# A change to a kernel

A Trainium2 kernel in raw Bass. Each change is traced through the code before it is run; then its result is given, and at the end why.

## The inputs

From the reference program:

~~~python
kernel_name = 'mk_seq_postln_d1_jaxref_r8_452bc5'
~~~

The reference program's inputs, by name, type and shape:

~~~text
L0_attn_x: float32 [4, 1024, 128]
L0_attn_delta: float32 [128, 2, 1]
L0_attn_alpha: float32 [128, 2, 1]
L0_attn_beta: float32 [128, 2, 1]
L0_attn_gamma: float32 [128, 2]
L0_attn_omega: float32 [128]
L0_ffn_router_w: float32 [8, 128]
L0_ffn_router_b: float32 [8]
L0_ffn_w1: float32 [8, 512, 128]
L0_ffn_b1: float32 [8, 512]
L0_ffn_w2: float32 [8, 128, 512]
L0_ffn_b2: float32 [8, 128]
L0_ffn_ln_w: float32 [128]
L0_ffn_ln_b: float32 [128]
~~~

## The kernel

This version passes the check below.

~~~python
import math
from contextlib import ExitStack
import concourse.bass as bass
from concourse import mybir
f32 = mybir.dt.float32
f32r = mybir.dt.float32r
bf16 = mybir.dt.bfloat16
i32 = mybir.dt.int32
ALU = mybir.AluOpType
ACT = mybir.ActivationFunctionType
AX = mybir.AxisListType
P = 128
BATCH, SEQ, D = 4, 1024, 128
T = BATCH * SEQ
E, FF, TOP = 8, 512, 2
FC = FF // P
CH = 2 * P
NCH = T // CH
NT = T // P
CB = SEQ // CH
SCALE = math.sqrt(0.5)
LN_EPS, FFN_EPS = 1e-5, 1e-12
BIG = 3.0e38
GROUPS = [4, 8, 14, 6]
G = len(GROUPS)
T0 = [sum(GROUPS[:g]) for g in range(G + 1)]
SLOTS = [TOP * m + E - 1 for m in GROUPS]
N0 = [sum(SLOTS[:g]) for g in range(G + 1)]
NS = N0[G]
PAIRS = NS // 2
assert T0[G] == NT and NS % 2 == 0 and all(m % 2 == 0 for m in GROUPS)
SCHEDULE = [
    ("A", 0, 2), ("R", 0), ("A", 2, 4), ("R", 1),
    ("AC", 0, 7, 6), ("R", 2), ("AC", 7, 3, 13), ("R", 3),
    ("C", 10, 2), ("DC", 12, 2, 0), ("C", 14, 8), ("DC", 22, 4, 2), ("C", 26, 13), ("DC", 39, 7, 6),
    ("D", 13, 3),
]
POOL = [("a", 0), ("a", 1), ("S", 0, 0, 8)] + [("a", a) for a in range(2, 6)]
for _k in range(5):
    POOL += [("S", 1, 3 * _k, 3), ("a", 6 + _k)]
POOL += [("S", 1, 15, 1), ("a", 11), ("a", 12)]
for _k in range(3):
    POOL += [("S", 2, 3 * _k, 3), ("a", 13 + _k)]
POOL += [("S", 2, 9, 19), ("g", 0), ("g", 1), ("1", 0), ("2", 0), ("1", 1), ("S", 3, 0, 12)]
POOL += [("g", 2), ("g", 3), ("2", 1), ("1", 2), ("g", 4), ("2", 2), ("1", 3), ("g", 5), ("2", 3), ("1", 4),
         ("2", 4), ("1", 5)]
POOL += [("g", 6), ("g", 7), ("2", 5), ("1", 6)]
for _d in range(7, 13):
    POOL += ([("g", _d + 1)] if _d < 12 else []) + [("2", _d - 1), ("1", _d)]
POOL += [("g", 13), ("2", 12), ("1", 13), ("g", 14), ("2", 13), ("1", 14), ("g", 15), ("2", 14), ("1", 15), ("2", 15)]
PREP_DVE = 12
def at_least(eng, sem, value):
    if not (isinstance(value, int) and value <= 0):
        eng.wait_ge(sem, value)
def repeat(eng, lo, hi, body):
    if hi - lo <= 1:
        for i in range(lo, hi):
            body(i)
    else:
        with eng.Fori(lo, hi) as i:
            body(i)
def segment(eng, n, body, last_apart=False, first=1):
    for i in range(first):
        body(i)
    hi = n - 1 if last_apart and n > 1 else n
    repeat(eng, first, hi, body)
    if hi < n:
        body(n - 1)
def ema_moe_kernel(nc, xT, prm, rows, rwT, w1T, w2T, b1, b2, out):
    xs_dram = nc.dram_tensor("slots_in", [NS * P, D], f32).ap()
    y_dram = nc.dram_tensor("slots_out", [NS * P, D], f32).ap()
    bias_dram = nc.dram_tensor("bias_parts", [3, E * FF + E * D], bf16).ap()
    ctx = ExitStack()
    with ctx:
        def sb(name, shape, dt=f32):
            return ctx.enter_context(nc.sbuf_tensor(name, shape, dt))
        def sem(name):
            return ctx.enter_context(nc.semaphore(name))
        x_sb = sb("x_sb", [P, T])
        x2 = sb("x2", [P, NT, D])
        w1h, w1l = sb("w1h", [P, E * FF], f32r), sb("w1l", [P, E * FF], f32r)
        w2 = sb("w2", [P, E * FF])
        yg = sb("yg", [P, NCH, 2 * TOP, D])
        stage = yg[:, :, :, :].rearrange("p a b c -> p (a b c)")
        bias = sb("bias", [P, E * FF + E * D], bf16)
        bcol = sb("bcol", [P, 40])
        bpart = sb("bpart", [P, 3, 40], bf16)
        prm_sb = sb("prm_sb", [P, 9])
        row_sb = sb("row_sb", [P, E + 2 * D])
        rb, lnw, lnb = row_sb[:, 0:E], row_sb[:, E:E + D], row_sb[:, E + D:E + 2 * D]
        rw_sb, rwc = sb("rw_sb", [P, E]), sb("rwc", [P, E])
        zeros = sb("zeros", [P, 8 * D])
        ident, centre = sb("ident", [P, P]), sb("centre", [P, P])
        ones, before = sb("ones", [P, P], bf16), sb("before", [P, P], bf16)
        power = sb("power", [P, 2])
        pa, q, cf, om = sb("pa", [P, 4]), sb("q", [P, 2]), sb("cf", [P, 2]), sb("om", [P, 1])
        keep = sb("keep", [P, NCH + 1])
        carry = sb("carry", [P, 2])
        h = sb("h", [P, 2, CH])
        t1, t2, v, th, p, s = (sb(n, [P, CH]) for n in ("t1", "t2", "v", "th", "p", "s"))
        st_a, mv_a, ve_a, rs_a = sb("st_a", [P, 2, 6]), sb("mv_a", [P, 2, 2]), sb("ve_a", [P, 2]), sb("rs_a", [P, 2])
        M = max(GROUPS)
        logit = sb("logit", [P, NT, E])
        oh = [sb("oh1", [P, M, E]), sb("oh2", [P, M, E])]
        ra, rk = sb("ra", [P, M, E]), sb("rk", [P, M, E])
        rm = [sb("rm1", [P, M]), sb("rm2", [P, M])]
        rkm, rd, rth = sb("rkm", [P, M]), sb("rd", [P, M]), sb("rth", [P, M])
        both = sb("both", [P, M, E], bf16)
        tot, inc = sb("tot", [P, E, M]), sb("inc", [P, E, M])
        nti, ends, base = sb("nti", [P, E]), sb("ends", [P, E]), sb("base", [P, E])
        fill = sb("fill", [P, E, M])
        spos = sb("spos", [P, M, E])
        slotf = sb("slotf", [P, TOP, M])
        slots = sb("slots", [P, TOP, NT], i32)
        wts = sb("wts", [P, TOP, NT])
        rev = sb("rev", [P, E])
        k128 = sb("k128", [P, M])
        restart = {m: sb(f"restart{m}", [P, E * m]) for m in sorted(set(GROUPS))}
        JM = max(SLOTS)
        jidx, ecmp, esum = sb("jidx", [1, JM]), sb("ecmp", [1, JM, E]), sb("esum", [1, JM])
        eid = sb("eid", [1, NS], i32)
        xs = sb("xs", [P, 2, D])
        xh, xl = sb("xh", [P, 2 * P], f32r), sb("xl", [P, 2 * P], f32r)
        g = [sb(f"g{k}", [P, FF]) for k in range(2)]
        gt = [sb(f"gt{k}", [P, FF]) for k in range(2)]
        y_sb = sb("y_sb", [P, 2, D])
        z, zn, u = sb("z", [P, 2, D]), sb("zn", [P, 2, D]), sb("u", [P, 2, D])
        o_sb = sb("o_sb", [P, 2, D])
        st_d = [sb(f"st_d{k}", [P, 2, 6]) for k in range(2)]
        mv_d = [sb(f"mv_d{k}", [P, 2, 2]) for k in range(2)]
        ve_d = [sb(f"ve_d{k}", [P, 2]) for k in range(2)]
        rs_d = [sb(f"rs_d{k}", [P, 2]) for k in range(2)]
        def pb(name):
            return ctx.enter_context(nc.psum_tensor(name, [P, 512], f32))
        bank_a, bank_x = pb("bank_a"), pb("bank_x")
        bank_z = [pb(f"bank_z{k}") for k in range(2)]
        bank_g = [pb(f"bank_g{k}") for k in range(2)]
        bank_y = [pb(f"bank_y{k}") for k in range(2)]
        pace = sb("pace", [P, 1])
        stok = bank_a[:, 0:CH]
        raw = bank_a[:, CH:CH + 2 * E]
        prm_in, row_in, rw_in, b_in = sem("prm_in"), sem("row_in"), sem("rw_in"), sem("b_in")
        x_in = [sem(f"x_in{k}") for k in range(4)]
        w_in = [sem(f"w_in{k}") for k in range(4)]
        bias_out, bias_back, cleared = sem("bias_out"), sem("bias_back"), sem("cleared")
        const = sem("const")
        pa_tanh = sem("pa_tanh")
        prep = sem("prep")
        rwc_ps = sem("rwc_ps")
        whigh, wlow = sem("whigh"), sem("wlow")
        h1_ready, h2_ready, carry_ready = sem("h1_ready"), sem("h2_ready"), sem("carry_ready")
        t1_ready, t2_ready, v_ready, th_ready = sem("t1_ready"), sem("t2_ready"), sem("v_ready"), sem("th_ready")
        p_ready, s_ready, stok_ready = sem("p_ready"), sem("s_ready"), sem("stok_ready")
        st_ready, mv_ready, ve_ready, rs_ready = sem("st_ready"), sem("mv_ready"), sem("ve_ready"), sem("rs_ready")
        x2_ready = sem("x2_ready")
        route = sem("route")
        both_ready, counted, rd_ready, rth_ready = sem("both_ready"), sem("counted"), sem("rd_ready"), sem("rth_ready")
        slots_ready = sem("slots_ready")
        scattered = [sem(f"scattered{k}") for k in range(G)]
        xs_in, xsT_ready, xh_ready, xl_ready = sem("xs_in"), sem("xsT_ready"), sem("xh_ready"), sem("xl_ready")
        z_ready, g_ready, gT_ready = sem("z_ready"), sem("g_ready"), sem("gT_ready")
        gt_ready, y_ready, y_moved = sem("gt_ready"), sem("y_ready"), sem("y_moved")
        y_out = sem("y_out")
        gathering = [sem(f"gathering{k}") for k in range(2)]
        gathered = sem("gathered")
        za_ready, z_done, dst_ready = sem("za_ready"), sem("z_done"), sem("dst_ready")
        dmv_ready, var1_ready, rs1_ready = sem("dmv_ready"), sem("var1_ready"), sem("rs1_ready")
        zn_ready, zw_ready, ub_ready, u_ready = sem("zn_ready"), sem("zw_ready"), sem("ub_ready"), sem("u_ready")
        dst2_ready, dmv2_ready = sem("dst2_ready"), sem("dmv2_ready")
        var2_ready, rs2_ready, o_ready, o_out = sem("var2_ready"), sem("rs2_ready"), sem("o_ready"), sem("o_out")
        block = ctx.enter_context(nc.Block())
        @block.sync
        def _(sp):
            sp.dma_start(prm_sb[:], prm).then_inc(prm_in, 16)
            XP = T // 4
            sp.dma_start(x_sb[:, 0:XP], xT[:, 0:XP]).then_inc(x_in[0], 16)
            sp.dma_start(rw_sb[:], rwT).then_inc(rw_in, 16)
            sp.dma_start(row_sb[:], rows.to_broadcast([P, E + 2 * D])).then_inc(row_in, 16)
            sp.dma_start(bcol[:, 0:32], b1).then_inc(b_in, 16)
            sp.dma_start(bcol[:, 32:40], b2).then_inc(b_in, 16)
            sp.wait_ge(const, 1)
            for n in range(0, NS, 8):
                k = min(8, NS - n)
                sp.dma_start(xs_dram[n * P:(n + k) * P, :].rearrange("(p r) d -> p (r d)", p=P),
                             zeros[:, 0:k * D]).then_inc(cleared, 16)
                if n == 8:
                    sp.dma_start(x_sb[:, XP:2 * XP], xT[:, XP:2 * XP]).then_inc(x_in[1], 16)
                    for k in range(4):
                        cols = slice(k * 2048, (k + 1) * 2048)
                        if k < 2:
                            sp.dma_start(stage[:, cols], w1T[:, cols]).then_inc(w_in[k], 16)
                        else:
                            cols = slice((k - 2) * 2048, (k - 1) * 2048)
                            sp.dma_start(w2[:, cols], w2T[:, cols]).then_inc(w_in[k], 16)
                    for k in range(2, 4):
                        sp.dma_start(x_sb[:, k * XP:(k + 1) * XP], xT[:, k * XP:(k + 1) * XP]).then_inc(x_in[k], 16)
                    sp.wait_ge(prep, PREP_DVE)
                    for r in range(3):
                        sp.dma_start(bias_dram[r, 0:E * FF].rearrange("(p c) -> p c", p=P),
                                     bpart[:, r, 0:32]).then_inc(bias_out, 16)
                        sp.dma_start(bias_dram[r, E * FF:].rearrange("(p c) -> p c", p=P),
                                     bpart[:, r, 32:40]).then_inc(bias_out, 16)
                    sp.wait_ge(bias_out, 6 * 16)
                    sp.wait_ge(const, 2)
                    sp.dma_start(bias[0:3, :], bias_dram).then_inc(bias_back, 16)
            def load(b):
                at_least(sp, xsT_ready, b)
                sp.dma_start(xs[:], xs_dram[bass.ds(b * 2 * P, 2 * P), :].rearrange("(k p) d -> p k d", p=P))\
                    .then_inc(xs_in, 16)
            def store_y(b):
                sp.wait_ge(y_moved, 2 * b + 2)
                sp.dma_start(y_dram[bass.ds(b * 2 * P, 2 * P), :].rearrange("(k p) d -> p k d", p=P), y_sb[:])\
                    .then_inc(y_out, 16)
            def store_o(d):
                sp.wait_ge(o_ready, d + 1)
                sp.dma_start(out[bass.ds(d * CH, CH), :].rearrange("(k p) d -> p k d", p=P), o_sb[:])\
                    .then_inc(o_out, 16)
            def group_wait(b):
                for k in range(G):
                    if N0[k] // 2 == b:
                        sp.wait_ge(scattered[k], 16 * TOP * GROUPS[k])
            first_of = [N0[k] // 2 for k in range(G)]
            def pairs(b0, n, d0=None):
                at = b0
                while at < b0 + n:
                    if at + 2 in first_of and at + 2 < PAIRS:
                        group_wait(at + 2)
                    end = at + 1
                    while end < b0 + n and end + 2 not in first_of and (end + 2 < PAIRS) == (at + 2 < PAIRS) \
                            and at >= 1 and (d0 != 0 or at >= b0 + 2):
                        end += 1
                    def body(b, at=at):
                        if at + 2 < PAIRS:
                            load(b + 2)
                        if at >= 1:
                            store_y(b - 1)
                        if d0 is not None and not (d0 == 0 and at < b0 + 2):
                            store_o(b - b0 + d0 - 2)
                    repeat(sp, at, end, body)
                    at = end
            group_wait(0)
            load(0)
            load(1)
            for seg in SCHEDULE:
                if seg[0] in ("C", "AC"):
                    pairs(seg[1], seg[2])
                elif seg[0] == "DC":
                    _, b0, n, d0 = seg
                    pairs(b0, n, d0)
                    if b0 + n == PAIRS:
                        store_y(PAIRS - 1)
                elif seg[0] == "D":
                    repeat(sp, seg[1] - 2, NCH, store_o)
            sp.wait_ge(o_out, 16 * NCH)
        @block.gpsimd
        def _(pool):
            pool.memset(zeros[:], 0.0).then_inc(const, 1)
            pool.memset(bias[:].bitcast(f32), 0.0).then_inc(const, 1)
            pool.memset(ident[:], 0.0).then_inc(const, 1)
            pool.memset(ones[:], 1.0).then_inc(const, 1)
            pool.wait_ge(const, 4)
            pool.affine_select(out=ident[:], in_=ident[:], compare_op=ALU.not_equal, fill=1.0, base=0,
                               pattern=[[-1, P]], channel_multiplier=1).then_inc(const, 1)
            pool.affine_select(out=before[:], in_=ones[:], compare_op=ALU.is_gt, fill=0.0, base=0,
                               pattern=[[1, P]], channel_multiplier=-1).then_inc(const, 1)
            pool.memset(power[:], -0.5).then_inc(const, 1)
            imprecise = dict(channel_multiplier=0, allow_small_or_imprecise_dtypes=True)
            pool.iota(rev[:], pattern=[[-1, E]], base=E, **imprecise).then_inc(const, 1)
            pool.iota(k128[:], pattern=[[P, M]], base=0, **imprecise).then_inc(const, 1)
            pool.iota(jidx[:], pattern=[[1, JM]], base=0, **imprecise).then_inc(const, 1)
            def scatter(gr, k0, n):
                if k0 == 0:
                    pool.wait_ge(slots_ready, gr + 1)
                    if gr == 0:
                        pool.wait_ge(cleared, 16 * -(-NS // 8))
                for k in range(k0, k0 + n):
                    t, top = T0[gr] + k // TOP, k % TOP
                    pool.indirect_dma_start(
                        out=xs_dram, out_offset=bass.IndirectOffsetOnAxis(ap=slots[:, top, t:t + 1], axis=0),
                        in_=x2[:, t, :], in_offset=None, bounds_check=NS * P - 1, oob_is_err=False,
                    ).then_inc(scattered[gr], 16)
            def gather(d):
                written = next(N0[gr + 1] * P for gr in range(G) if 2 * d < T0[gr + 1])
                for gr in range(G):
                    if 2 * d == T0[gr]:
                        pool.wait_ge(y_out, 16 * ((N0[gr + 1] - 1) // 2 + 1))
                if d >= 2:
                    pool.wait_ge(gathering[d % 2], 64 * (d // 2))
                for k in range(2):
                    for top in range(TOP):
                        pool.indirect_dma_start(
                            out=yg[:, d, 2 * k + top, :], out_offset=None, in_=y_dram[0:written, :],
                            in_offset=bass.IndirectOffsetOnAxis(ap=slots[:, top, 2 * d + k:2 * d + k + 1], axis=0),
                            bounds_check=written - 1, oob_is_err=False,
                        ).then_inc(gathering[d % 2], 16)
            for item in POOL:
                kind, d = item[0], item[1]
                if kind == "a":
                    pool.wait_ge(ve_ready, d + 1)
                    pool.tensor_tensor(rs_a[:], ve_a[:], power[:], ALU.pow).then_inc(rs_ready, 1)
                elif kind == "S":
                    scatter(*item[1:])
                elif kind == "g":
                    gather(d)
                elif kind == "1":
                    pool.wait_ge(gathering[d % 2], 64 * (d // 2 + 1))
                    pool.engine_nop().then_inc(gathered, 1)
                    pool.wait_ge(var1_ready, d + 1)
                    pool.tensor_tensor(rs_d[0][:], ve_d[0][:], power[:], ALU.pow).then_inc(rs1_ready, 1)
                else:
                    pool.wait_ge(var2_ready, d + 1)
                    pool.tensor_tensor(rs_d[1][:], ve_d[1][:], power[:], ALU.pow).then_inc(rs2_ready, 1)
        @block.scalar
        def _(act):
            act.wait_ge(prm_in, 16)
            act.activation(pa[:], prm_sb[:, 0:4], ACT.Tanh, scale=0.5).then_inc(pa_tanh, 1)
            def split_high():
                for k in range(2):
                    cols = slice(k * 2048, (k + 1) * 2048)
                    act.wait_ge(w_in[k], 16)
                    act.activation(w1h[:, cols], stage[:, cols], ACT.Copy).then_inc(whigh, 1)
            def scale_h1(a):
                act.wait_ge(h1_ready, a + 1)
                if isinstance(a, int) and a == 0:
                    act.wait_ge(prep, 6)
                else:
                    act.wait_ge(t2_ready, a)
                act.activation(t1[:], h[:, 0, :], ACT.Copy, scale=cf[:, 0:1]).then_inc(t1_ready, 1)
            def tanh_v(a):
                act.wait_ge(v_ready, a + 1)
                at_least(act, p_ready, a)
                act.activation(th[:], v[:], ACT.Tanh).then_inc(th_ready, 1)
            def high_x(b):
                act.wait_ge(xsT_ready, b + 1)
                act.activation(xh[:], bank_x[:, 0:2 * P], ACT.Copy).then_inc(xh_ready, 1)
            def gelu(n, k):
                act.wait_ge(z_ready, n + 1)
                act.activation(g[k][:], bank_z[k][:], ACT.Gelu).then_inc(g_ready, 1)
            def move_g(n, k):
                act.wait_ge(gT_ready, n + 1)
                act.activation(gt[k][:], bank_g[k][:], ACT.Copy).then_inc(gt_ready, 1)
            def move_y(n, k, first=False):
                act.wait_ge(y_ready, n + 1)
                if k == 0 and not first:
                    act.wait_ge(y_out, 8 * n)
                act.activation(y_sb[:, k, :], bank_y[k][:, 0:D], ACT.Copy).then_inc(y_moved, 1)
            def pair(b, a=None):
                first, last = isinstance(b, int) and b == 0, isinstance(b, int) and b == PAIRS - 1
                if a is not None:
                    scale_h1(a)
                gelu(2 * b, 0)
                if not first:
                    move_g(2 * b - 1, 1)
                if a is not None:
                    tanh_v(a)
                if not last:
                    high_x(b + 1)
                gelu(2 * b + 1, 1)
                move_g(2 * b, 0)
                if not first:
                    move_y(2 * b - 2, 0, first=isinstance(b, int) and b == 1)
                    move_y(2 * b - 1, 1)
            groups_routed = 0
            for seg in SCHEDULE:
                kind = seg[0]
                if kind == "A":
                    repeat(act, seg[1], seg[1] + 1, lambda a: (scale_h1(a), tanh_v(a)))
                    repeat(act, seg[1] + 1, seg[1] + seg[2], lambda a: (scale_h1(a), tanh_v(a)))
                elif kind == "R":
                    gr = seg[1]
                    act.wait_ge(rd_ready, gr + 1)
                    act.activation(rth[:, 0:GROUPS[gr]], rd[:, 0:GROUPS[gr]], ACT.Tanh, scale=0.5)\
                        .then_inc(rth_ready, 1)
                    if gr == 0:
                        split_high()
                    if gr == 1:
                        high_x(0)
                elif kind == "AC":
                    _, b0, n, a0 = seg
                    segment(act, n, lambda i, b0=b0, a0=a0: pair(b0 + i, a0 + i), first=2 if b0 == 0 else 1)
                elif kind == "C":
                    segment(act, seg[2], lambda i, b0=seg[1]: pair(b0 + i), seg[1] + seg[2] == PAIRS)
                elif kind == "DC":
                    _, b0, n, d0 = seg
                    segment(act, n, lambda i, b0=b0: pair(b0 + i), b0 + n == PAIRS)
                    if b0 + n == PAIRS:
                        move_g(NS - 1, 1)
                        move_y(NS - 2, 0)
                        move_y(NS - 1, 1)
        @block.tensor
        def _(pe):
            pe.wait_ge(prep, 7)
            pe.wait_ge(rw_in, 16)
            pe.matmul(bank_a[:, 0:E], centre[:], rw_sb[:], start=True, stop=True).then_inc(rwc_ps, 1)
            pe.wait_ge(prep, 8)
            def turn_s(a):
                pe.wait_ge(s_ready, a + 1)
                at_least(pe, x2_ready, a)
                for k in range(2):
                    pe.transpose(stok[:, k * P:(k + 1) * P], s[:, k * P:(k + 1) * P], ident[:])
                for k in range(2):
                    last = pe.matmul(raw[:, k * E:(k + 1) * E], s[:, k * P:(k + 1) * P], rwc[:], start=True, stop=True)
                last.then_inc(stok_ready, 1)
            def turn_x(b):
                pe.wait_ge(xs_in, 16 * (b + 1))
                at_least(pe, xl_ready, b)
                for k in range(2):
                    last = pe.transpose(bank_x[:, k * P:(k + 1) * P], xs[:, k, :], ident[:])
                last.then_inc(xsT_ready, 1)
            def expert(n):
                return pe.value_load(eid[0:1, bass.ds(n, 1)], min_val=0, max_val=E - 1)
            def up(b, k):
                e = expert(2 * b + k)
                cols = bass.ds(e * FF, FF)
                if k == 0:
                    pe.wait_ge(xl_ready, b + 1)
                at_least(pe, g_ready, 2 * b + k - 1)
                xhk, xlk = xh[:, k * P:(k + 1) * P], xl[:, k * P:(k + 1) * P]
                zb = bank_z[k][:]
                pe.matmul(zb, xhk, w1h[:, cols], start=True, stop=False)
                pe.matmul(zb, xhk, w1l[:, cols], start=False, stop=False)
                pe.matmul(zb, xlk, w1h[:, cols], start=False, stop=False)
                pe.matmul(zb, ones[:], bias[:, cols], start=False, stop=True).then_inc(z_ready, 1)
            def turn_g(n, k):
                pe.wait_ge(g_ready, n + 1)
                at_least(pe, gt_ready, n - 1)
                for c in range(FC):
                    last = pe.transpose(bank_g[k][:, c * P:(c + 1) * P], g[k][:, c * P:(c + 1) * P], ident[:])
                last.then_inc(gT_ready, 1)
            def down(n, k):
                e = expert(n)
                pe.wait_ge(gt_ready, n + 1)
                at_least(pe, y_moved, n - 1)
                yb = bank_y[k][:, 0:D]
                for c in range(FC):
                    pe.matmul(yb, gt[k][:, c * P:(c + 1) * P], w2[:, bass.ds(e * FF + c * P, P)],
                              start=(c == 0), stop=False)
                pe.matmul(yb, ones[:], bias[:, bass.ds(e * D + E * FF, D)], start=False, stop=True)\
                    .then_inc(y_ready, 1)
            def pair(b, a=None):
                first, last = isinstance(b, int) and b == 0, isinstance(b, int) and b == PAIRS - 1
                up(b, 0)
                if not first:
                    turn_g(2 * b - 1, 1)
                    down(2 * b - 2, 0)
                up(b, 1)
                if not last:
                    turn_x(b + 1)
                turn_g(2 * b, 0)
                if not first:
                    down(2 * b - 1, 1)
                if a is not None:
                    turn_s(a)
            for seg in SCHEDULE:
                kind = seg[0]
                if kind == "A":
                    segment(pe, seg[2], lambda i, a0=seg[1]: turn_s(a0 + i))
                elif kind == "R":
                    gr = seg[1]
                    m = GROUPS[gr]
                    pe.wait_ge(both_ready, gr + 1)
                    pe.wait_ge(x2_ready, T0[gr + 1] // 2)
                    mm = both[:].rearrange("p t e -> p (t e)")[:, 0:m * E]
                    pe.matmul(bank_a[:, 0:m * E], before[:], mm, start=True, stop=True)
                    pe.matmul(bank_a[:, P:P + m * E], ones[:], mm, start=True, stop=True).then_inc(counted, 1)
                    pe.wait_ge(slots_ready, gr + 1)
                    if gr == 1:
                        turn_x(0)
                        pe.wait_ge(wlow, 2)
                        for k in range(2, 4):
                            pe.wait_ge(w_in[k], 16)
                        pe.wait_ge(bias_back, 16)
                elif kind == "AC":
                    _, b0, n, a0 = seg
                    segment(pe, n, lambda i, b0=b0, a0=a0: pair(b0 + i, a0 + i), first=2 if b0 == 0 else 1)
                elif kind == "C":
                    segment(pe, seg[2], lambda i, b0=seg[1]: pair(b0 + i), seg[1] + seg[2] == PAIRS)
                elif kind == "DC":
                    _, b0, n, d0 = seg
                    segment(pe, n, lambda i, b0=b0: pair(b0 + i), b0 + n == PAIRS)
                    if b0 + n == PAIRS:
                        turn_g(NS - 1, 1)
                        down(NS - 2, 0)
                        down(NS - 1, 1)
        @block.vector
        def _(dve):
            steps = [0]
            def prepared(ins):
                ins.then_inc(prep, 1)
                steps[0] += 1
            dve.memset(carry[:], 0.0).then_inc(carry_ready, 1)
            dve.memset(keep[:], 1.0).then_inc(route, 1)
            for m in restart:
                dve.memset(restart[m][:], 1.0).then_inc(route, 1)
            ROUTE0 = 1 + len(restart)
            dve.wait_ge(route, ROUTE0)
            dve.memset(keep[:, 0:NCH + 1:CB], 0.0).then_inc(route, 1)
            for m in restart:
                dve.memset(restart[m][:, 0:E * m:m], 0.0).then_inc(route, 1)
            ROUTE0 = 2 * ROUTE0
            rc = [ROUTE0]
            def link(ins):
                rc[0] += 1
                ins.then_inc(route, 1)
                dve.wait_ge(route, rc[0])
            dve.wait_ge(pa_tanh, 1)
            prepared(dve.tensor_scalar(pa[:], pa[:], 0.5, 0.5, ALU.mult, ALU.add))
            dve.wait_ge(prep, 1)
            prepared(dve.tensor_tensor(q[:], pa[:, 0:2], pa[:, 2:4], ALU.mult))
            prepared(dve.tensor_tensor(cf[:], pa[:, 0:2], prm_sb[:, 4:6], ALU.mult))
            dve.wait_ge(prep, 3)
            prepared(dve.tensor_scalar(q[:], q[:], -1.0, 1.0, ALU.mult, ALU.add))
            prepared(dve.tensor_scalar(om[:], prm_sb[:, 8:9], 0.5, None, ALU.mult))
            prepared(dve.scalar_tensor_tensor(cf[:], cf[:], 0.5 * SCALE, prm_sb[:, 6:8], ALU.mult, ALU.mult))
            dve.wait_ge(const, 10)
            prepared(dve.tensor_scalar(centre[:], ident[:], -1.0 / D, None, ALU.add))
            dve.wait_ge(rwc_ps, 1)
            prepared(dve.tensor_copy(rwc[:], bank_a[:, 0:E]))
            dve.wait_ge(b_in, 32)
            prepared(dve.tensor_copy(bpart[:, 0, :], bcol[:]))
            dve.wait_ge(prep, 9)
            prepared(dve.tensor_tensor(bcol[:], bcol[:], bpart[:, 0, :], ALU.subtract))
            dve.wait_ge(prep, 10)
            prepared(dve.tensor_copy(bpart[:, 1, :], bcol[:]))
            dve.wait_ge(prep, 11)
            prepared(dve.tensor_tensor(bpart[:, 2, :], bcol[:], bpart[:, 1, :], ALU.subtract))
            dve.wait_ge(prep, PREP_DVE)
            assert steps[0] == PREP_DVE
            def mix_1(a):
                xc = x_sb[:, bass.ds(a * CH, CH)]
                dve.wait_ge(carry_ready, a + 1)
                for n, ready in ((0, h1_ready), (1, h2_ready)):
                    dve.tensor_tensor_scan(h[:, n, :], q[:, n:n + 1].to_broadcast([P, CH]), xc,
                                           carry[:, n:n + 1], ALU.mult, ALU.add).then_inc(ready, 1)
                dve.wait_ge(h2_ready, a + 1)
                dve.tensor_tensor(carry[:], h[:, :, CH - 1], keep[:, bass.ds(a + 1, 1)].to_broadcast([P, 2]),
                                  ALU.mult).then_inc(carry_ready, 1)
                dve.wait_ge(t1_ready, a + 1)
                dve.scalar_tensor_tensor(t2[:], h[:, 1, :], cf[:, 1:2], t1[:], ALU.mult, ALU.add)\
                    .then_inc(t2_ready, 1)
                dve.wait_ge(t2_ready, a + 1)
                dve.scalar_tensor_tensor(v[:], xc, om[:, 0:1], t2[:], ALU.mult, ALU.add).then_inc(v_ready, 1)
            def mix_2(a):
                xc = x_sb[:, bass.ds(a * CH, CH)]
                dve.wait_ge(th_ready, a + 1)
                dve.scalar_tensor_tensor(p[:], th[:], 1.0, v[:], ALU.add, ALU.mult).then_inc(p_ready, 1)
                dve.wait_ge(p_ready, a + 1)
                dve.tensor_tensor(s[:], p[:], xc, ALU.add).then_inc(s_ready, 1)
            def mix_3(a):
                dve.wait_ge(stok_ready, a + 1)
                for k in range(2):
                    last = dve.bn_stats(st_a[:, k, :], stok[:, k * P:(k + 1) * P])
                last.then_inc(st_ready, 1)
                dve.wait_ge(st_ready, a + 1)
                dve.memset(pace[:], 0.0)
                for k in range(2):
                    last = dve.bn_aggr(mv_a[:, k, :], st_a[:, k, :])
                last.then_inc(mv_ready, 1)
                dve.wait_ge(mv_ready, a + 1)
                dve.tensor_scalar(ve_a[:], mv_a[:, :, 1], LN_EPS, None, ALU.add).then_inc(ve_ready, 1)
            def mix_4(a):
                dve.wait_ge(rs_ready, a + 1)
                for k in range(2):
                    dve.tensor_scalar(logit[:, bass.ds(2 * a + k, 1), :].rearrange("p a e -> p (a e)"),
                                      raw[:, k * E:(k + 1) * E], rs_a[:, k:k + 1], None, ALU.mult)
                for k in range(2):
                    last = dve.tensor_scalar(x2[:, bass.ds(2 * a + k, 1), :].rearrange("p a e -> p (a e)"),
                                             stok[:, k * P:(k + 1) * P], mv_a[:, k, 0:1], rs_a[:, k:k + 1],
                                             ALU.subtract, ALU.mult)
                last.then_inc(x2_ready, 1)
            def route_group(gr):
                m, t0 = GROUPS[gr], T0[gr]
                full = [P, m, E]
                lg = logit[:, t0:t0 + m, :]
                o1, o2, wa, wk = (x[:, 0:m, :] for x in (oh[0], oh[1], ra, rk))
                revb = rev[:, :].rearrange("p (a e) -> p a e", a=1).to_broadcast(full)
                def over_e(x):
                    return x[:, 0:m].rearrange("p (t a) -> p t a", a=1).to_broadcast(full)
                def first_max(src, mx, o):
                    link(dve.tensor_reduce(mx[:, 0:m], src, AX.X, ALU.max))
                    link(dve.tensor_tensor(wk, src, over_e(mx), ALU.is_equal))
                    link(dve.tensor_tensor(wk, wk, revb, ALU.mult))
                    link(dve.tensor_reduce(rkm[:, 0:m], wk, AX.X, ALU.max))
                    link(dve.tensor_tensor(o, wk, over_e(rkm), ALU.is_equal))
                if gr == 0:
                    dve.wait_ge(row_in, 16)
                dve.wait_ge(x2_ready, (t0 + m) // 2)
                link(dve.tensor_tensor(lg, lg, rb.rearrange("p (a e) -> p a e", a=1).to_broadcast(full), ALU.add))
                first_max(lg, rm[0], o1)
                link(dve.tensor_scalar(wa, o1, -BIG, 0.5 * BIG, ALU.mult, ALU.add))
                link(dve.tensor_tensor(wa, wa, lg, ALU.min))
                first_max(wa, rm[1], o2)
                dve.tensor_tensor(rd[:, 0:m], rm[0][:, 0:m], rm[1][:, 0:m], ALU.subtract).then_inc(rd_ready, 1)
                dve.tensor_tensor(both[:, 0:m, :], o1, o2, ALU.add).then_inc(both_ready, 1)
                dve.wait_ge(counted, gr + 1)
                pos = bank_a[:, 0:m * E].rearrange("p (t e) -> p t e", e=E)
                totp = bank_a[:, P:P + m * E].rearrange("p (t e) -> p e t", e=E)
                totg = tot[:].rearrange("p e t -> p (e t)")[:, 0:E * m]
                incg = inc[:].rearrange("p e t -> p (e t)")[:, 0:E * m]
                tot3, inc3 = (x.rearrange("p (e t) -> p e t", t=m) for x in (totg, incg))
                link(dve.tensor_copy(tot3, totp))
                link(dve.tensor_tensor_scan(incg, restart[m][:], totg, 0.0, ALU.mult, ALU.add))
                fill3 = fill[:].rearrange("p e t -> p (e t)")[:, 0:E * m].rearrange("p (e t) -> p e t", t=m)
                link(dve.tensor_tensor(fill3, inc3[:, :, m - 1:m].to_broadcast([P, E, m]),
                                       k128[:, 0:m].rearrange("p (a t) -> p a t", a=1).to_broadcast([P, E, m]),
                                       ALU.is_gt))
                link(dve.tensor_reduce(nti[:], fill3, AX.X, ALU.add))
                link(dve.tensor_tensor_scan(ends[:], ones_e, nti[:], 0.0, ALU.mult, ALU.add))
                link(dve.tensor_tensor(base[:], ends[:], nti[:], ALU.subtract))
                link(dve.tensor_scalar(base[:], base[:], float(P), float(N0[gr] * P), ALU.mult, ALU.add))
                link(dve.tensor_tensor(inc3, inc3, tot3, ALU.subtract))
                link(dve.tensor_tensor(inc3, inc3, base[:].rearrange("p (e a) -> p e a", a=1)
                                       .to_broadcast([P, E, m]), ALU.add))
                link(dve.tensor_tensor(spos[:, 0:m, :], pos, inc3.rearrange("p e t -> p t e"), ALU.add))
                for k, o in enumerate((o1, o2)):
                    link(dve.tensor_tensor(wk, o, spos[:, 0:m, :], ALU.mult))
                    link(dve.tensor_reduce(slotf[:, k, 0:m], wk, AX.X, ALU.add))
                J = SLOTS[gr]
                link(dve.tensor_tensor(ecmp[0:1, 0:J, :],
                                       ends[0:1, :].rearrange("p (a e) -> p a e", a=1).to_broadcast([1, J, E]),
                                       jidx[0:1, 0:J].rearrange("p (j a) -> p j a", a=1).to_broadcast([1, J, E]),
                                       ALU.is_le))
                link(dve.tensor_reduce(esum[0:1, 0:J], ecmp[0:1, 0:J, :], AX.X, ALU.add))
                dve.tensor_scalar(eid[0:1, N0[gr]:N0[gr] + J], esum[0:1, 0:J], float(E - 1), None, ALU.min)
                dve.tensor_copy(slots[:, :, t0:t0 + m], slotf[:, :, 0:m]).then_inc(slots_ready, 1)
                dve.wait_ge(rth_ready, gr + 1)
                dve.tensor_scalar(wts[:, 0, t0:t0 + m], rth[:, 0:m], 0.5, 0.5, ALU.mult, ALU.add)
                link(dve.tensor_scalar(wts[:, 1, t0:t0 + m], rth[:, 0:m], -0.5, 0.5, ALU.mult, ALU.add))
            ones_e = restart[min(restart)][:, 1:2].to_broadcast([P, E])
            def split_low():
                for k in range(2):
                    cols = slice(k * 2048, (k + 1) * 2048)
                    dve.wait_ge(whigh, k + 1)
                    dve.tensor_tensor(w1l[:, cols], stage[:, cols], w1h[:, cols].bitcast(f32), ALU.subtract)\
                        .then_inc(wlow, 1)
            def low_x(b):
                dve.wait_ge(xh_ready, b + 1)
                dve.tensor_tensor(xl[:], bank_x[:, 0:2 * P], xh[:].bitcast(f32), ALU.subtract).then_inc(xl_ready, 1)
            def close_1(d):
                dve.wait_ge(gathered, d + 1)
                src = [yg[:, bass.ds(d, 1), j, :].rearrange("p a e -> p (a e)") for j in range(4)]
                w = [[wts[:, top, bass.ds(2 * d + k, 1)] for top in range(2)] for k in range(2)]
                for k in range(2):
                    xk = x2[:, bass.ds(2 * d + k, 1), :].rearrange("p a e -> p (a e)")
                    last = dve.scalar_tensor_tensor(z[:, k, :], src[2 * k], w[k][0], xk, ALU.mult, ALU.add)
                last.then_inc(za_ready, 1)
                dve.wait_ge(za_ready, d + 1)
                for k in range(2):
                    last = dve.scalar_tensor_tensor(z[:, k, :], src[2 * k + 1], w[k][1], z[:, k, :], ALU.mult, ALU.add)
                last.then_inc(z_done, 1)
                stats(d, 0, z, z_done, dst_ready, dmv_ready, FFN_EPS, var1_ready)
            def stats(d, j, src, src_ready, st_sem, mv_sem, eps, var_sem):
                dve.wait_ge(src_ready, d + 1)
                for k in range(2):
                    last = dve.bn_stats(st_d[j][:, k, :], src[:, k, :])
                last.then_inc(st_sem, 1)
                dve.wait_ge(st_sem, d + 1)
                dve.memset(pace[:], 0.0)
                for k in range(2):
                    last = dve.bn_aggr(mv_d[j][:, k, :], st_d[j][:, k, :])
                last.then_inc(mv_sem, 1)
                dve.wait_ge(mv_sem, d + 1)
                dve.tensor_scalar(ve_d[j][:], mv_d[j][:, :, 1], eps, None, ALU.add).then_inc(var_sem, 1)
            def close_2(d):
                dve.wait_ge(rs1_ready, d + 1)
                for k in range(2):
                    last = dve.tensor_scalar(zn[:, k, :], z[:, k, :], mv_d[0][:, k, 0:1], rs_d[0][:, k:k + 1],
                                             ALU.subtract, ALU.mult)
                last.then_inc(zn_ready, 1)
                dve.wait_ge(zn_ready, d + 1)
                full = [P, 2, D]
                dve.tensor_tensor(zn[:], zn[:], lnw.rearrange("p (a e) -> p a e", a=1).to_broadcast(full),
                                  ALU.mult).then_inc(zw_ready, 1)
                dve.wait_ge(zw_ready, d + 1)
                dve.tensor_tensor(zn[:], zn[:], lnb.rearrange("p (a e) -> p a e", a=1).to_broadcast(full),
                                  ALU.add).then_inc(ub_ready, 1)
                dve.wait_ge(ub_ready, d + 1)
                dve.tensor_tensor(u[:], zn[:], x2[:, bass.ds(2 * d, 2), :], ALU.add).then_inc(u_ready, 1)
                stats(d, 1, u, u_ready, dst2_ready, dmv2_ready, LN_EPS, var2_ready)
            def close_3(d):
                dve.wait_ge(rs2_ready, d + 1)
                at_least(dve, o_out, 16 * d)
                for k in range(2):
                    last = dve.tensor_scalar(o_sb[:, k, :], u[:, k, :], mv_d[1][:, k, 0:1], rs_d[1][:, k:k + 1],
                                             ALU.subtract, ALU.mult)
                last.then_inc(o_ready, 1)
            def pair(b, before=None, behind=None):
                if before:
                    before()
                if not (isinstance(b, int) and b == PAIRS - 1):
                    low_x(b + 1)
                if behind:
                    behind()
            def close(d):
                begins = isinstance(d, int)
                if not (begins and d < 2):
                    close_3(d - 2)
                if not (begins and d < 1):
                    close_2(d - 1)
                close_1(d)
            for seg in SCHEDULE:
                kind = seg[0]
                if kind in ("A", "AC"):
                    a0 = seg[-1] if kind == "AC" else seg[1]
                    n = seg[2]
                    for k in range(4):
                        if a0 * CH <= k * SEQ < (a0 + n) * CH or (a0 * CH // SEQ == k):
                            dve.wait_ge(x_in[k], 16)
                    def body(i, kind=kind, a0=a0, b0=seg[1]):
                        begins = isinstance(i, int) and i == 0
                        a = a0 + i
                        def before_s():
                            if not begins:
                                mix_4(a - 1)
                            mix_2(a)
                        mix_1(a)
                        before_s()
                        if kind == "AC":
                            pair(b0 + i)
                        mix_3(a)
                    segment(dve, n, body)
                    mix_4(a0 + n - 1)
                elif kind == "R":
                    route_group(seg[1])
                    if seg[1] == 0:
                        split_low()
                    if seg[1] == 1:
                        low_x(0)
                elif kind == "C":
                    segment(dve, seg[2], lambda i, b0=seg[1]: pair(b0 + i), seg[1] + seg[2] == PAIRS)
                elif kind == "DC":
                    _, b0, n, d0 = seg
                    segment(dve, n, lambda i, b0=b0, d0=d0: pair(b0 + i, behind=lambda: close(d0 + i)),
                            b0 + n == PAIRS, first=2 if d0 == 0 else 1)
                else:
                    _, d0, n = seg
                    repeat(dve, d0, d0 + n, close)
                    close_3(NCH - 2)
                    close_2(NCH - 1)
                    close_3(NCH - 1)
_INS = ["xT", "prm", "rows", "rwT", "w1T", "w2T", "b1", "b2"]
def kernel(**inputs):
    import numpy as np
    import concourse.bacc as bacc
    from concourse.bass_utils import run_bass_kernel_spmd
    x = {k: np.asarray(v) for k, v in inputs.items()}
    x = {k.replace("L0_attn_", "").replace("L0_ffn_", ""): v for k, v in x.items()}
    laid = {
        "xT": x["x"].reshape(T, D).T,
        "prm": np.concatenate([x[k].reshape(D, -1) for k in ("delta", "alpha", "beta", "gamma", "omega")], axis=1),
        "rows": np.concatenate([x[k].reshape(1, -1) for k in ("router_b", "ln_w", "ln_b")], axis=1),
        "rwT": x["router_w"].T,
        "w1T": x["w1"].transpose(2, 0, 1).reshape(D, E * FF),
        "w2T": x["w2"].reshape(E, D, FC, P).transpose(3, 0, 2, 1).reshape(P, E * FF),
        "b1": x["b1"].reshape(P, E * FF // P),
        "b2": x["b2"].reshape(P, E * D // P),
    }
    nc = bacc.Bacc("TRN2", target_bir_lowering=False, num_devices=1)
    arrays, args = {}, []
    for name in _INS:
        a = np.ascontiguousarray(laid[name])
        arrays[f"in_{name}"] = a
        args.append(nc.dram_tensor(f"in_{name}", a.shape, mybir.dt.from_np(a.dtype), kind="ExternalInput").ap())
    args.append(nc.dram_tensor("out_0", (T, D), f32, kind="ExternalOutput").ap())
    ema_moe_kernel(nc, *args)
    r = run_bass_kernel_spmd(nc, [arrays], core_ids=[0])
    return r.results[0]["out_0"].reshape(BATCH, SEQ, D)
~~~

## The check

Each version is built for the chip and then run in the instruction-level simulator with its race detector on. The run must end, and the outputs must be finite and agree with the reference within bounds. A version can fail by a data race, a semaphore race, a deadlock, NaN or inf, wrong values, a read of memory that it has not written, or a refusal by the build. The simulator fills memory that was never written with NaN and refuses most reads of bytes that still belong to an earlier tile. The race detector takes semaphore waits and drains, with what follows from them, as order. Queue order serves between TensorE's matmuls and transposes, except in the row-tile case below; on another engine it does not order a compute instruction's write after an earlier compute instruction's read, whatever the distance. It also counts as data races, when nothing orders them, two engines on one PSUM bank and 32-partition quadrant, reads included; two matmuls from different row tiles of one tiling mode into one bank and quadrant; and two Pool instructions in which different Q7 cores both read or both write the same 16 partitions, the cores being counted from each operand's start partition. A wait on an engine's compute instruction covers its earlier compute instructions. Most reads of SBUF or PSUM bytes last written under another tensor's name are refused, padding included.

## Change 1, to the kernel above

~~~diff
--- before.py
+++ after.py
@@ -82,7 +82,8 @@
         w2 = sb("w2", [P, E * FF])
         yg = sb("yg", [P, NCH, 2 * TOP, D])
         stage = yg[:, :, :, :].rearrange("p a b c -> p (a b c)")
-        bias = sb("bias", [P, E * FF + E * D], bf16)
+        bias = sb("bias", [P, 2, E, FF], bf16)
+        b1_rows, b2_rows = (bias[:, k].rearrange("p e f -> p (e f)") for k in range(2))
         bcol = sb("bcol", [P, 40])
         bpart = sb("bpart", [P, 3, 40], bf16)
         prm_sb = sb("prm_sb", [P, 9])
@@ -118,7 +119,7 @@
         restart = {m: sb(f"restart{m}", [P, E * m]) for m in sorted(set(GROUPS))}
         JM = max(SLOTS)
         jidx, ecmp, esum = sb("jidx", [1, JM]), sb("ecmp", [1, JM, E]), sb("esum", [1, JM])
-        eid = sb("eid", [1, NS], i32)
+        eid = sb("eid", [1, PAIRS + 1, 4], i32)
         xs = sb("xs", [P, 2, D])
         xh, xl = sb("xh", [P, 2 * P], f32r), sb("xl", [P, 2 * P], f32r)
         g = [sb(f"g{k}", [P, FF]) for k in range(2)]
@@ -201,8 +202,10 @@
                         sp.dma_start(bias_dram[r, E * FF:].rearrange("(p c) -> p c", p=P),
                                      bpart[:, r, 32:40]).then_inc(bias_out, 16)
                     sp.wait_ge(bias_out, 6 * 16)
-                    sp.wait_ge(const, 2)
-                    sp.dma_start(bias[0:3, :], bias_dram).then_inc(bias_back, 16)
+                    sp.wait_ge(const, 3)
+                    sp.dma_start(b1_rows[0:3, :], bias_dram[:, 0:E * FF]).then_inc(bias_back, 16)
+                    sp.dma_start(bias[0:3, 1, :, 0:D], bias_dram[:, E * FF:].rearrange("r (e d) -> r e d", e=E))\
+                        .then_inc(bias_back, 16)
             def load(b):
                 at_least(sp, xsT_ready, b)
                 sp.dma_start(xs[:], xs_dram[bass.ds(b * 2 * P, 2 * P), :].rearrange("(k p) d -> p k d", p=P))\
@@ -255,10 +258,11 @@
         @block.gpsimd
         def _(pool):
             pool.memset(zeros[:], 0.0).then_inc(const, 1)
-            pool.memset(bias[:].bitcast(f32), 0.0).then_inc(const, 1)
+            pool.memset(b1_rows, 0.0).then_inc(const, 1)
+            pool.memset(bias[:, 1, :, 0:D], 0.0).then_inc(const, 1)
             pool.memset(ident[:], 0.0).then_inc(const, 1)
             pool.memset(ones[:], 1.0).then_inc(const, 1)
-            pool.wait_ge(const, 4)
+            pool.wait_ge(const, 5)
             pool.affine_select(out=ident[:], in_=ident[:], compare_op=ALU.not_equal, fill=1.0, base=0,
                                pattern=[[-1, P]], channel_multiplier=1).then_inc(const, 1)
             pool.affine_select(out=before[:], in_=ones[:], compare_op=ALU.is_gt, fill=0.0, base=0,
@@ -407,11 +411,13 @@
                 for k in range(2):
                     last = pe.transpose(bank_x[:, k * P:(k + 1) * P], xs[:, k, :], ident[:])
                 last.then_inc(xsT_ready, 1)
-            def expert(n):
-                return pe.value_load(eid[0:1, bass.ds(n, 1)], min_val=0, max_val=E - 1)
-            def up(b, k):
-                e = expert(2 * b + k)
-                cols = bass.ds(e * FF, FF)
+            def experts(b):
+                _, values = nc.values_load_multi_w_load_instructions(
+                    eid[0:1, bass.ds(b, 1), :], engines=[mybir.EngineType.PE], min_val=0, max_val=(E - 1) * FF,
+                    skip_runtime_bounds_check_because="counts of experts, kept to E - 1 by a minimum on the chip")
+                return values
+            def up(b, k, e):
+                cols = bass.ds(e, FF)
                 if k == 0:
                     pe.wait_ge(xl_ready, b + 1)
                 at_least(pe, g_ready, 2 * b + k - 1)
@@ -420,35 +426,35 @@
                 pe.matmul(zb, xhk, w1h[:, cols], start=True, stop=False)
                 pe.matmul(zb, xhk, w1l[:, cols], start=False, stop=False)
                 pe.matmul(zb, xlk, w1h[:, cols], start=False, stop=False)
-                pe.matmul(zb, ones[:], bias[:, cols], start=False, stop=True).then_inc(z_ready, 1)
+                pe.matmul(zb, ones[:], b1_rows[:, cols], start=False, stop=True).then_inc(z_ready, 1)
             def turn_g(n, k):
                 pe.wait_ge(g_ready, n + 1)
                 at_least(pe, gt_ready, n - 1)
                 for c in range(FC):
                     last = pe.transpose(bank_g[k][:, c * P:(c + 1) * P], g[k][:, c * P:(c + 1) * P], ident[:])
                 last.then_inc(gT_ready, 1)
-            def down(n, k):
-                e = expert(n)
+            def down(n, k, e):
                 pe.wait_ge(gt_ready, n + 1)
                 at_least(pe, y_moved, n - 1)
                 yb = bank_y[k][:, 0:D]
                 for c in range(FC):
-                    pe.matmul(yb, gt[k][:, c * P:(c + 1) * P], w2[:, bass.ds(e * FF + c * P, P)],
+                    pe.matmul(yb, gt[k][:, c * P:(c + 1) * P], w2[:, bass.ds(e + c * P, P)],
                               start=(c == 0), stop=False)
-                pe.matmul(yb, ones[:], bias[:, bass.ds(e * D + E * FF, D)], start=False, stop=True)\
+                pe.matmul(yb, ones[:], b2_rows[:, bass.ds(e, D)], start=False, stop=True)\
                     .then_inc(y_ready, 1)
             def pair(b, a=None):
                 first, last = isinstance(b, int) and b == 0, isinstance(b, int) and b == PAIRS - 1
-                up(b, 0)
+                before0, before1, own0, own1 = experts(b)
+                up(b, 0, own0)
                 if not first:
                     turn_g(2 * b - 1, 1)
-                    down(2 * b - 2, 0)
-                up(b, 1)
+                    down(2 * b - 2, 0, before0)
+                up(b, 1, own1)
                 if not last:
                     turn_x(b + 1)
                 turn_g(2 * b, 0)
                 if not first:
-                    down(2 * b - 1, 1)
+                    down(2 * b - 1, 1, before1)
                 if a is not None:
                     turn_s(a)
             for seg in SCHEDULE:
@@ -469,7 +475,7 @@
                         pe.wait_ge(wlow, 2)
                         for k in range(2, 4):
                             pe.wait_ge(w_in[k], 16)
-                        pe.wait_ge(bias_back, 16)
+                        pe.wait_ge(bias_back, 32)
                 elif kind == "AC":
                     _, b0, n, a0 = seg
                     segment(pe, n, lambda i, b0=b0, a0=a0: pair(b0 + i, a0 + i), first=2 if b0 == 0 else 1)
@@ -480,8 +486,9 @@
                     segment(pe, n, lambda i, b0=b0: pair(b0 + i), b0 + n == PAIRS)
                     if b0 + n == PAIRS:
                         turn_g(NS - 1, 1)
-                        down(NS - 2, 0)
-                        down(NS - 1, 1)
+                        before0, before1, _, _ = experts(PAIRS)
+                        down(NS - 2, 0, before0)
+                        down(NS - 1, 1, before1)
         @block.vector
         def _(dve):
             steps = [0]
@@ -489,6 +496,7 @@
                 ins.then_inc(prep, 1)
                 steps[0] += 1
             dve.memset(carry[:], 0.0).then_inc(carry_ready, 1)
+            dve.memset(eid[0:1, 0, 0:2], 0)
             dve.memset(keep[:], 1.0).then_inc(route, 1)
             for m in restart:
                 dve.memset(restart[m][:], 1.0).then_inc(route, 1)
@@ -512,7 +520,7 @@
             prepared(dve.tensor_scalar(q[:], q[:], -1.0, 1.0, ALU.mult, ALU.add))
             prepared(dve.tensor_scalar(om[:], prm_sb[:, 8:9], 0.5, None, ALU.mult))
             prepared(dve.scalar_tensor_tensor(cf[:], cf[:], 0.5 * SCALE, prm_sb[:, 6:8], ALU.mult, ALU.mult))
-            dve.wait_ge(const, 10)
+            dve.wait_ge(const, 11)
             prepared(dve.tensor_scalar(centre[:], ident[:], -1.0 / D, None, ALU.add))
             dve.wait_ge(rwc_ps, 1)
             prepared(dve.tensor_copy(rwc[:], bank_a[:, 0:E]))
@@ -621,7 +629,12 @@
                                        jidx[0:1, 0:J].rearrange("p (j a) -> p j a", a=1).to_broadcast([1, J, E]),
                                        ALU.is_le))
                 link(dve.tensor_reduce(esum[0:1, 0:J], ecmp[0:1, 0:J, :], AX.X, ALU.add))
-                dve.tensor_scalar(eid[0:1, N0[gr]:N0[gr] + J], esum[0:1, 0:J], float(E - 1), None, ALU.min)
+                for n0 in (N0[gr], N0[gr] + 1):
+                    j0, b, k = n0 - N0[gr], n0 // 2, n0 % 2
+                    cnt = (J - j0 + 1) // 2
+                    for row, col in ((b, 2 + k), (b + 1, k)):
+                        dve.tensor_scalar(eid[0:1, row:row + cnt, col], esum[0:1, j0:J:2], float(E - 1), float(FF),
+                                          ALU.min, ALU.mult)
                 dve.tensor_copy(slots[:, :, t0:t0 + m], slotf[:, :, 0:m]).then_inc(slots_ready, 1)
                 dve.wait_ge(rth_ready, gr + 1)
                 dve.tensor_scalar(wts[:, 0, t0:t0 + m], rth[:, 0:m], 0.5, 0.5, ALU.mult, ALU.add)
~~~

### Trace

1. The diff, hunk by hunk.
- `bias` becomes `[P, 2, E, FF]` bf16, with views `b1_rows` and `b2_rows` of 4096 columns each.
- `eid` becomes `[1, PAIRS + 1, 4]` i32.
- SP waits `const` 3 and issues two bias DMAs on `bias_back`.
- Pool has two bias memsets in place of one, and its `const` wait goes from 4 to 5.
- PE: `experts(b)` loads a whole row of four values of `eid`, already multiplied by FF. `up` takes `e` as an argument.
- `up` reads `b1_rows`, `down` reads `b2_rows[:, ds(e, D)]` and `w2[:, ds(e + c*P, P)]`, and `pair` loads once at its top.
- The `bias_back` wait goes from 16 to 32.
- The tail calls `experts(PAIRS)`.
- DVE adds `memset(eid[0:1, 0, 0:2], 0)`.
- The DVE `const` wait goes from 10 to 11.
- `route_group` writes each slot's expert twice, in strided columns.

2. Constants. SLOTS = 2m + 7 = [15, 23, 35, 19], N0 = [0, 15, 38, 73, 92], NS = 92 and PAIRS = 46. The last DC segment ends at 39 + 7 = 46, which agrees. `eid` has 47 rows of 4.

3. `const` counts. Pool increments in this order: zeros 1, `b1_rows` 2, b2 part 3, ident 4, ones 5, two `affine_select` 6 and 7, power 8, three iotas 9 to 11. SP's `wait_ge(const, 3)` covers both bias memsets before the DMAs overwrite partitions 0 to 2. Pool's `wait_ge(const, 5)` covers ident and ones, and DVE's 11 is the full count. The two memsets are neighbours on Pool. Both start at partition 0, so each Q7 core writes its own 16 partitions, and the bytes are disjoint. All three waits match the new count.

4. Space. `bias` grows from 5120·2 = 10240 to 8192·2 = 16384 bytes, and `eid` from 368 to 752. The large tensors per partition are x_sb, x2, w1h, w1l and w2 at 16384 each (81920), yg 32768, bias 16384, zeros 4096, h 2048, six of 1024 (6144), g and gt 8192, xs, xh, xl, y_sb, z, zn, u and o_sb 8192. That is 159744. The routing and constant tensors add under 15 KiB. The total is near 171 KiB, far below the roughly 208 KiB usable.

5. Bias reads. Does `b2_rows[:, ds(e, D)]` touch unwritten padding? With e = expert·512, it reads columns expert·512 to expert·512 + 127, which is `bias[:, 1, expert, 0:D]`. `pool.memset(bias[:, 1, :, 0:D], 0.0)` writes exactly those bytes, and the second DMA fills rows 0 to 2 from `"r (e d) -> r e d"`. The padding D:FF is never addressed. Two DMAs of 16 give 32, and `pe.wait_ge(bias_back, 32)` needs both to land. `w2[:, ds(e + c*P, P)]` peaks at 3584 + 384 + 128 = 4096, inside the tensor.

6. `eid` writes. For each n0, `j0, b, k = n0 - N0[gr], n0 // 2, n0 % 2` and `cnt = (J - j0 + 1) // 2`.
- Group 0, n0 = 0: cnt 8, rows 0–7 column 2, rows 1–8 column 0. n0 = 1: cnt 7, rows 0–6 column 3, rows 1–7 column 1.
- Group 1, n0 = 15: b 7, k 1, cnt 12, rows 7–18 column 3, rows 8–19 column 1. n0 = 16: b 8, cnt 11, rows 8–18 column 2, rows 9–19 column 0.
- Group 2, n0 = 38: cnt 18, rows 19–36 column 2, rows 20–37 column 0. n0 = 39: cnt 17, rows 19–35 column 3, rows 20–36 column 1.
- Group 3, n0 = 73: b 36, k 1, cnt 10, rows 36–45 column 3, rows 37–46 column 1. n0 = 74: b 37, cnt 9, rows 37–45 column 2, rows 38–46 column 0.

The source `esum[0:1, j0:J:2]` has cnt elements in each case: 8 and 7 for J = 15, 10 and 9 for J = 19. No element is written twice. Row 0 columns 0 and 1 come from the new memset. Rows 0 to 45 are complete.

7. Row 46. Columns 0 and 1 hold slots 90 and 91. Is anything written to columns 2 and 3? The "own" writes end at row 45, and the only memset is `eid[0:1, 0, 0:2]`. No line writes `eid[0, 46, 2:4]`. The tail runs `before0, before1, _, _ = experts(PAIRS)`, whose access pattern is `eid[0:1, bass.ds(b, 1), :]`, all four columns, bytes 736 to 751. Discarding two values in Python does not narrow that pattern, so bytes 744 to 751 are read unwritten. How the builder splits the load is not printed, but the printed pattern names those bytes. The runtime bounds check is skipped, and the two values feed no address, so this shows as a read of unwritten memory and not as wrong values.

8. Order of earlier loads against DVE writes. PE passes `wait_ge(slots_ready, gr + 1)` at each R segment. The increment sits on the `tensor_copy` after the four `eid` writes, and a wait on an engine's compute instruction covers its earlier compute instructions, the initial memset included.
- Pairs 0–6 follow R1 and read rows 0–6, all written by group 0 and the initial memset.
- Pairs 7–9 follow R2, and pairs 10–45 follow R3.

Can a group write a row while PE reads it? Group 2 writes rows 19 and up during R2, after PE has read only rows 0–6. Group 3 writes rows 36 and up, and PE has read only rows 0–9. The bytes are disjoint, and each row is complete before its load.

9. Pair semantics. For b = 7, row 7 holds slots 12, 13, 14 and 15. `down(12, 0, before0)`, `down(13, 1, before1)`, `up(7, 0, own0)` and `up(7, 1, own1)` each get the right expert. For b = 0 the two zeros are loaded and left unused because `first` skips both `down` calls. Moving the load to the top of `pair` removes no wait, since `expert(n)` carried none.

10. Legality. The strided i32 output from fp32 `min` then `mult` gives at most 7·512 = 3584, which is exact. The memset of `eid` is an SBUF write on DVE beside memsets of other tensors. Four values per pair are now live on PE, where four were loaded singly before. The Trainium skill does not say how many registers that may use, so a build refusal cannot be read from the printed lines.

11. Weighing. The counts on `const` and `bias_back`, the bias layout and rows 0–45 of `eid` all close. The load of row 46 names two words that no instruction writes, on every schedule, after pair 45. No earlier fault was found. The outputs would not depend on those words, so a pass is possible only if that load goes unchecked. The forecast is a failure at `experts(PAIRS)` by a read of never-written memory.

Verdict before the run: it reads memory that it has not written, or goes out of bounds (chance of passing: 17 in 100).

### Result

The version read memory that it had not written, or went out of bounds.

~~~text
RuntimeError: Attempt to read data for sbuf tensor eid (id: 72) accessed memory that's partially uninitialized
~~~

## Trying a fix

Step 7 found this fault. The message names tensor `eid` as partially uninitialized, which fits row 46: columns 0 and 1 are written by group 3, while `eid[0, 46, 2:4]` is written by nothing and `experts(PAIRS)` loads all four columns. The repair must write those two words before group 3's `slots_ready`.

~~~diff
--- before.py
+++ after.py
@@ -498,4 +498,5 @@
             dve.memset(carry[:], 0.0).then_inc(carry_ready, 1)
             dve.memset(eid[0:1, 0, 0:2], 0)
+            dve.memset(eid[0:1, PAIRS, 2:4], 0)
             dve.memset(keep[:], 1.0).then_inc(route, 1)
             for m in restart:
~~~

Row 46 becomes complete: the new memset writes columns 2 and 3, group 3 writes columns 0 and 1, and no other line touches those bytes. PE's last `slots_ready` wait covers the memset as an earlier DVE instruction. No semaphore count or space total changes. The remaining risk is a fault that the first one hid, such as a value out of range or a bias layout slip; the recounts in the trace speak against both. Chance of passing: 88 in 100.

The patched version passed the check.

The run confirms that writing `eid[0, 46, 2:4]` lets the version pass in the simulator; the patched version was not run on a chip. The patch cures the read, adds no wait and keeps the whole change. The zeros that it writes are loaded and discarded, so they change no result. The first try's "must write those two words" is too strong: a tail load of columns 0 and 1 alone would not need them. "No other line touches those bytes" holds for writes; `experts(PAIRS)` reads them.

## Why change 1 failed

The check's rule decides the case: a register load of SBUF bytes that the version has not written is refused, even when the program discards the values. Before the change, each `expert(n)` loaded one word with n below NS. `route_group` had written that word before the `slots_ready` increment on which PE waited.

By the code, the two words feed no address and the runtime bounds check is skipped, so only the checker objects. The failing version was not run on a chip.

The trace in hindsight. Step 7 decided it, with the row ranges of step 6, and both hold. Step 7 left open how the builder splits the load. The refusal, and the pass once the two words alone were written, settle that the load covers them. Step 8's "each row is complete before its load" holds for rows 0 to 45 and is false for row 46, as step 7 shows.

The doubt in step 11 that the load might go unchecked is settled the same way. The doubt in step 10 about four live values on PE is settled by the build accepting the failing version and the patched version, which keeps `experts` unchanged. The trace named no second fault, and the run of the patched version showed none.

To carry over. When single-word register loads are replaced by a load of a whole table row, list the writer of every column of every row that is loaded, including columns whose values the code discards. The first row, and an extra tail row filled only by shifted writes, are the places to check first.
